# Multi-head cross-attention with a null key, then a feed-forward block

A Trainium2 kernel in raw Bass, and a series of changes to it. Each change is traced through the code, then its result is given.

The kernel handles sixteen heads as eight pairs; each pair runs four query blocks of 512 queries over thirteen key tiles, giving 52 steps in 26 cycles of two. For each step the scalar engine (even steps) or the vector engine (odd steps) seeds `ps_s[0]` or `ps_s[1]` with the block's `shift`, the tensor engine adds the scores, and the scalar engine writes the `Exp` into one of eight `prob` ring slots. The tensor engine multiplies `prob` with the values into `ps_o`, while GpSimd, the vector engine and the tensor engine share the softmax sums according to `sums_of`, `BY_VECTOR` and `BY_TENSOR`. `plan_pair` spreads the maxima, the next pair's projections and the small jobs over the cycles, and the small jobs use the `ps_o` bank that is idle. Counting semaphores such as `p_made`, `x_free`, `sums_p` and `y_job_made` order all engines.

## The inputs

The reference program's inputs, by name, type and shape:

~~~text
x: float32 [1, 2048, 256]
ctx_768: float32 [1, 1601, 192]
mask_BxS2_bf1: bool [1, 1601]
L0_xattn_g_norm: float32 [256]
L0_xattn_null_kv: float32 [2, 64]
L0_xattn_Wq: float32 [256, 1024]
L0_xattn_Wkv: float32 [192, 2048]
L0_xattn_Wout: float32 [1024, 256]
L0_xattn_g_out: float32 [256]
L0_ffn_k0: bool [512, 1024]
L0_ffn_k1: bool [1024, 1024]
L0_ffn_k2: bool [1024, 256]
L0_ffn_s0: float32 []
L0_ffn_s1: float32 []
L0_ffn_s2: float32 []
~~~

## The kernel

This version passes the check below. Parts that the changes do not touch are left out, as marked.

~~~python
from contextlib import ExitStack
import concourse.bass as bass
from concourse import mybir
F32 = mybir.dt.float32
F32R = mybir.dt.float32r
U8 = mybir.dt.uint8
ALU = mybir.AluOpType
ACT = mybir.ActivationFunctionType
AX = mybir.AxisListType
P = 128
SEQ, DIM = 2048, 256
CTX, CDIM = 1601, 192
HEADS, HD = 16, 64
INNER = HEADS * HD
PAIRS = HEADS // 2
QT = SEQ // P
QB, QW = 4, 512
DC = DIM // P
KEYS = CTX + 1
KT = (KEYS + P - 1) // P
KPAD = KT * P
NULL_TILE, NULL_ROW = CTX // P, CTX % P
CAUG = CDIM + 2
C1 = CAUG - P
KCH = KPAD // 4
MXW = 512
MXF = KEYS // MXW
MXR = KEYS - MXF * MXW
MXJ = 4 * MXF + 1
QH = QT // 2
SW = QW // 2
FF = 1024
FK = FF // P
EPS = 1e-5
SCALE = float(HD) ** -0.5
MASKED = -30000.0
STEPS = QB * KT
CYCLES = STEPS // 2
RING = 8
S_BUFS = 2
BY_VECTOR = {QB * PAIRS - 2: (2, 3, 4, 5), QB * PAIRS - 1: (5, 6, 7, 8)}
BY_TENSOR = {b: (12,) for b in range(QB * PAIRS - 1)} | {QB * PAIRS - 1: (11, 12)}
assert STEPS % 2 == 0 and (STEPS - RING // 2) % RING == 0
assert MXF == 3 and 0 < MXR and MXR % 2 == 0 and 4 * MXR <= 512 and KPAD % 4 == 0
CT_N = (KT + 1) // 2
XT_N = QT // 2
V_BESIDE_K = [0, 2, 2, 3]
K_AT, Q_AT, MX_AT, L_AT, C_AT = (4, 5, 6, 10), (11, 14, 18, 19), (22, 3, 9, 16), (9, 15, 22, 2), (17, 18)
RECIP_AT = (11, 17, 24, 4)
HEAD_SA = 8
def plan_pair(first, last):
    plan = [{"pre": [], "post": [], "C": [], "spare": []} for _ in range(CYCLES)]
    stream = [(0, qb, j) for qb in range(1, QB) for j in range(MXJ)][HEAD_SA:]
    if not last:
        stream += [(1, 0, j) for j in range(MXJ)] + [(1, 1, j) for j in range(HEAD_SA)]
    x = 0
    for c in range(CYCLES):
        for where in ("pre", "post"):
            if x < len(stream):
                plan[c][where].append((x, stream[x]))
                x += 1
    y = 0
    for c in range(CYCLES):
        jobs = []
        if not last:
            jobs += [("K", 1, i) for i in range(4) if K_AT[i] == c] + [("Q", 1, i) for i in range(4) if Q_AT[i] == c]
        for qb in range(QB):
            if MX_AT[qb] == c and not (last and qb == 0):
                jobs.append(("MX", 1 if qb == 0 else 0, qb))
            if L_AT[qb] == c and not (first and qb == QB - 1):
                jobs.append(("L", -1 if qb == QB - 1 else 0, qb))
        for job in jobs:
            assert c not in (0, 7, 13, 20)
            plan[c]["spare"].append((y, job))
            y += 1
        if last and c in C_AT:
            assert x >= len(stream)
            plan[c]["C"].append((x, C_AT.index(c)))
            x += 1
    return plan, x, y
PLAN_FIRST, X_FIRST, Y_FIRST = plan_pair(True, False)
PLAN, X_PAIR, Y_PAIR = plan_pair(False, False)
PLAN_LAST, X_LAST, Y_LAST = plan_pair(False, True)
assert X_FIRST == X_PAIR
def plan_head():
    values = iter([("V", h, part) for h in range(2 * KT) for part in range(2)])
    order = [("CT", i) for i in range(CT_N)]
    for c in range(4):
        order += [("K", c)] + [next(values) for _ in range(V_BESIDE_K[c])]
    def queries(c):
        return [("XT", 2 * c), next(values), ("XT", 2 * c + 1), next(values), ("Q", c), next(values)]
    for c in range(4):
        order += queries(c)
    for j in range(MXJ):
        order += [("SA", 0, j), next(values)]
    for j in range(HEAD_SA):
        order += [("SA", 1, j), next(values)]
        if j == 0:
# ... lines 99 to 101 left out
    for job in order:
        if job[0] in ("CT", "XT", "V"):
            out.append((None, job))
        elif job[0] == "SA":
            out.append((x, job))
            x += 1
# ... lines 108 to 111 left out
HEAD, HEAD_X, HEAD_Y = plan_head()
def spare_bank(c):
    ended = sum(c > (KT * (qb + 1) - 1) // 2 + 1 for qb in range(QB - 1))
    return 1 - ended % 2, ended
def y_before(plan, step):
    return sum(len(plan[i]["spare"]) for i in range(step // 2 + 1))
def sums_of(b):
    order = [kt for kt in range(KT) if kt not in BY_VECTOR.get(b, ()) + BY_TENSOR.get(b, ())]
    return order + ["D"] if b in BY_VECTOR and b < QB * PAIRS - 1 else order
def sums_until(b):
    return 1 + sum(len(sums_of(a)) - 1 for a in range(b))
def freed_by(b, kt):
    return sums_until(b) + max(sums_of(b).index(kt), 1)
def sums_job(plan, dn, qb):
    return next(y for at in plan for y, job in at["spare"] if job == ("L", dn, qb))
def steps_of_bank(r, b):
    return (KT * b + 1 - r) // 2
# ... lines 129 to 138 left out
ROOT, ORDER = plan_chain()
CHAIN_N = len(ORDER)
def rows(g):
    return slice(HD * g, HD * g + HD)
def quarter(q):
    return slice(32 * q, 32 * q + 32)
def xattn_ffn_kernel(nc, x, ctx_in, mask, g_norm, null_kv, wq, wkv, wout, g_out, k0, k1, k2, s0, s1, s2, out):
    v_dram = nc.dram_tensor("v_scratch", [PAIRS, P, KT, P], F32, kind="Internal").ap()
    o_dram = nc.dram_tensor("o_scratch", [PAIRS, P, SEQ], F32, kind="Internal").ap()
    s_dram = nc.dram_tensor("s_scratch", [PAIRS, QB, 2, QW], F32, kind="Internal").ap()
    m_dram = nc.dram_tensor("m_scratch", [PAIRS, QB, 2, QW], F32, kind="Internal").ap()
    r_dram = nc.dram_tensor("r_scratch", [PAIRS, QB, 2, QW], F32, kind="Internal").ap()
    with ExitStack() as es:
        def psum(name, shape):
            return es.enter_context(nc.psum_tensor(name, shape, F32))
        def sem(name):
            return es.enter_context(nc.semaphore(name))
# ... lines 156 to 201 left out
        end_early = at[""]
        prob = sb("prob", [P, RING, 2, QW])
        end_head = at[""]
        vp1 = sb("vp1", [P, KT, P])
        at["vp0"] = at[""]
        vp = [sb("vp0", [P, KT, P]), vp1]
        acc = [sb(f"acc{r}", [P, 2, QW]) for r in range(2)]
        end_all = at[""]
        assert end_all <= nc.sbuf_usable_end, end_all
# ... lines 211 to 324 left out
        def is_first(pair):
            return isinstance(pair[0], int) and pair[0] == 0
        def x_count(j, pair):
            if pair is None:
                return j
            return X_PAIR * pair[0] + HEAD_X + j
        def head_x(j):
            return ps_s[0] if j % 2 else ps_x
        def y_count(j, pair):
            if pair is None:
                return j
            if is_first(pair):
                return HEAD_Y + j
            return Y_PAIR * pair[0] + (HEAD_Y + Y_FIRST - Y_PAIR) + j
        def y_bank(c, j, pair):
            return ps_o[j % 2] if pair is None else ps_o[spare_bank(c)[0]]
        def slot(u, s):
            return (STEPS * u + s) % RING
        FIRST_PAIR, LAST_PAIR = (0, 0, 0), (PAIRS - 1, (PAIRS - 1) // 2, (PAIRS - 1) % 2)
# ... lines 344 to 353 left out
        def turns_before(b):
            return 0 if isinstance(b, int) and b == 0 else 8 * b - 4
        def blocks(n, qb):
            return QB * n + qb
# ... lines 358 to 363 left out
        def _(sp):
# ... lines 365 to 373 left out
            def load_x(c):
                sp.dma_start(xs[:, 4 * c:4 * c + 4, :], x[0, c * QW:(c + 1) * QW, :].rearrange("(t p) d -> p t d", p=P)).then_inc(ld_x[c], 16)
# ... lines 376 to 391 left out
            def store_v(kt):
                sp.wait_ge(vh_free, 2 * (kt + 1))
                sp.dma_start(v_dram[:, :, kt, :].rearrange("r p d -> p r d"),
                             vsb[kt % 2][:, :].rearrange("p (r d) -> p r d", d=P)).then_inc(v_stored[kt % 2], 16)
# ... lines 396 to 406 left out
            def set_shift(n, qb):
                store_shift(n, qb)
                spread_shift(n, qb)
# ... lines 410 to 427 left out
            def store_o(n, qb):
                sp.wait_ge(norm_done, blocks(n, qb) + 1)
                sp.dma_start(o_dram[n, :, qb * QW:(qb + 1) * QW], o_sb[qb % 2][:, :]).then_inc(o_stored[qb % 2], 16)
            stores = 1
            for _, job in HEAD:
                if job[0] == "V" and job[1] % 2 and job[2]:
                    store_v(job[1] // 2)
                    stores += 1
                    if stores == 1:
                        spread_shift(0, 0)
                elif job[0] == "MX":
                    store_shift(0, 0)
                    stores = 0
# ... lines 441 to 443 left out
            def load_ot(b):
                sp.dma_start(otb[:, :, :], o_dram[:, :, bass.ds(b * QW, QW)].rearrange("k p q -> p k q")).then_inc(ot_loaded, 16)
            def body(pair, plan, first, last):
                n, half, u = pair
                nn, nhalf, nu = after(pair)
                if not last:
                    sp.wait_ge(q_lo, QB * (n + 1))
                    sp.wait_ge(k_lo, 4 * (n + 1))
                    load_pair_weights(sp, nn, nu)
                if not first:
                    store_o(n - 1, 2)
                    sp.wait_ge(pv_done, RING + STEPS * n)
                if not last:
                    sp.dma_start(vp[nu][:, :, :], v_dram[nn]).then_inc(v_loaded[nu], 16)
                if not first:
                    store_sums(n - 1, 3)
                    spread_sums(n - 1, 3)
                set_shift(n, 1)
                if not first:
                    store_rec(n - 1, 3)
                    spread_rec(n - 1, 3)
                    store_o(n - 1, 3)
                store_sums(n, 0)
                spread_sums(n, 0)
                set_shift(n, 2)
                store_rec(n, 0)
                spread_rec(n, 0)
                store_o(n, 0)
                if last:
                    sp.wait_ge(o_stored[0], 16 * (2 * PAIRS - 1))
                    load_ot(0)
                store_sums(n, 1)
                spread_sums(n, 1)
                set_shift(n, 3)
                store_rec(n, 1)
                spread_rec(n, 1)
                store_o(n, 1)
                if last:
                    sp.wait_ge(y0_var, 2)
                    sp.wait_ge(o_stored[1], 16 * (2 * PAIRS - 1))
                    load_ot(1)
                store_sums(n, 2)
                spread_sums(n, 2)
                if not last:
                    set_shift(nn, 0)
                store_rec(n, 2)
                spread_rec(n, 2)
                if last:
                    store_o(n, 2)
                    store_sums(n, 3)
                    spread_sums(n, 3)
                    store_rec(n, 3)
                    spread_rec(n, 3)
                    store_o(n, 3)
# ... lines 498 to 514 left out
        def _(gp):
# ... lines 516 to 539 left out
            def add(n, u, qb, i):
                b = blocks(n, qb)
                a = acc[qb % 2][:, :, :]
                kt = sums_of(b)[i]
                if kt == "D":
                    gp.wait_ge(sums_d, 2 * list(BY_VECTOR).index(b) + 2)
                    term = acc_d[:, :, :]
                else:
                    gp.wait_ge(p_made, S_BUFS + STEPS * n + KT * qb + kt + 1)
                    term = prob[:, slot(u, KT * qb + kt), :, :]
                gp.wait_ge(sums_p, sums_until(b) + i - 1)
                so_far = prob[:, slot(u, KT * qb), :, :] if i == 1 else a
                gp.tensor_tensor(a, so_far, term, ALU.add).then_inc(sums_p, 1)
            def normalise_o(n, qb):
# ... lines 554 to 565 left out
            def body(pair, plan, first, last):
                n, half, u = pair
                for qb in range(QB):
                    order = sums_of(blocks(n, qb))
                    for i in range(1, len(order)):
                        if last and qb == 2 and order[i] == 11:
                            root_of_block_0(0)
                        if last and qb == 3 and order[i] == 9:
                            root_of_block_0(1)
                        add(n, u, qb, i)
                        if qb == 0 and i == 1 and not first:
                            normalise_o(n - 1, 2)
                    if qb == 0 and not first:
                        normalise_o(n - 1, 3)
                    if qb:
                        if qb < 3:
                            normalise_o(n, qb - 1)
# ... lines 583 to 599 left out
        def _(act):
            act.sem_inc(p_made, S_BUFS)
            act.sem_inc(f_free, 3)
            def spare(c, j, job, pair):
                at = y_count(j, pair)
                ps = y_bank(c, j, pair)
                if job[0] in "KQ":
# ... lines 607 to 611 left out
                    else:
                        cols = slice(job[2] * QW, (job[2] + 1) * QW)
                        act.activation(qh[nu][:, cols], ps[:, :], ACT.Copy).then_inc(q_hi, 1)
                elif job[0] == "MX":
                    _, dn, qb = job
                    n = 0 if pair is None else pair[0] + dn
# ... lines 618 to 654 left out
            for n, job in HEAD:
                if job[0] == "CT":
# ... lines 657 to 662 left out
                    if i >= CT_N - 2:
                        root()
                elif job[0] == "XT":
                    t = 2 * job[1]
                    i = CT_N + job[1]
                    act.wait_ge(tr_made, i + 1)
                    for c in range(DC):
                        copied = act.activation(xT[:, c, t * P:(t + 2) * P], ps_tr[i % 2][:, c * 2 * P:(c + 1) * 2 * P],
                                                ACT.Copy, scale=gcol[:, c:c + 1])
                    copied.then_inc(tr_free, 1)
                elif job[0] == "V":
                    if job[2]:
                        evac_v(job[1])
                elif job[0] != "SA":
                    spare(0, n, ("MX", 0, 0) if job[0] == "MX" else (job[0], 0, job[1]), None)
                    if job in (("K", 1), ("K", 2)):
                        root()
                    if job == ("K", 3):
                        act.wait_ge(gcol_made, 1)
            def load_ffn_weights(i):
                if i == 0:
                    act.wait_ge(k_lo, 4 * PAIRS)
                    act.wait_ge(q_lo, QB * PAIRS)
                    act.dma_start(k1raw[:, :, :], k1.rearrange("(c p) n -> p c n", p=P)).then_inc(ld_raw, 16)
                elif i == 1:
                    act.dma_start(k0raw[:, :, :], k0.rearrange("(c p) n -> p c n", p=P)).then_inc(ld_raw, 16)
                elif i == 2:
                    act.dma_start(k2raw[:, :, :], k2.rearrange("(c p) n -> p c n", p=P)).then_inc(ld_raw, 16)
                elif i == 3:
                    act.dma_start(wo_sb[:, :, :], wout.rearrange("(c p) n -> p c n", p=P)).then_inc(ld_wo, 16)
                else:
                    act.dma_start(gout[:, :], g_out.unsqueeze(0).broadcast_to([P, DIM])).then_inc(ld_gout, 16)
            def last_sums():
                act.wait_ge(y_job_made, y_count(Y_LAST, LAST_PAIR) + 1)
                act.wait_ge(s_stored, 32 * (QB * PAIRS - 1))
                act.activation(s_sb[:, :], ps_last[:, 0:SW], ACT.Copy).then_inc(s_copied, 1)
            def scale_block_0(r, tiles):
                act.wait_ge(y0_root, 4 * (r + 1))
                for t in tiles:
                    act.activation(y0[:, t, :], (xres if r else y0)[:, t, :], ACT.Identity, bias=y0nm[r][:, t:t + 1],
                                   scale=y0rs[r][:, t:t + 1]).then_inc(y0_scaled, 1)
            def seed(n, s):
                qb, kt = s // KT, s % KT
                if kt < S_BUFS:
                    act.wait_ge(shift_set[qb], 16 * (n + 1))
                if n or s:
                    act.wait_ge(p_made, STEPS * n + s + 1)
                else:
                    act.wait_ge(x_free, HEAD_X)
                act.activation(ps_s[0][:, :, :], shift[qb % 2][:, :, :], ACT.Copy).then_inc(seeded[0], 1)
            def body(pair, plan, first, last):
                n, half, u = pair
                if first:
                    seed(0, 0)
                for c in range(CYCLES):
                    for s in (2 * c, 2 * c + 1):
                        kt = s % KT
                        act.wait_ge(s_made, STEPS * n + s + 1)
                        if s >= RING or not first:
                            old = s - RING if s >= RING else s - RING + STEPS
                            m = n if s >= RING else n - 1
                            act.wait_ge(pv_done, STEPS * n + s + 1)
                            b = blocks(m, old // KT)
                            if old % KT in BY_VECTOR.get(b, ()):
                                act.wait_ge(sums_d, 2 * list(BY_VECTOR).index(b) + 2)
                            elif old % KT in BY_TENSOR.get(b, ()):
                                act.wait_ge(y_job_made, y_count(sums_job(plan, m - n, old // KT), pair) + 1)
                            else:
                                act.wait_ge(sums_p, freed_by(b, old % KT))
                        act.activation(prob[:, slot(u, s), :, :], ps_s[s % S_BUFS][:, :, :], ACT.Exp,
                                       bias=keybias[:, kt:kt + 1], scale=SCALE).then_inc(p_made, 1)
                    if c < CYCLES - 1:
                        seed(n, 2 * c + 2)
                    elif not last:
                        seed(n + 1, 0)
                    if c == K_AT[0] and first:
                        for r in range(2):
                            act.wait_ge(v_stored[r], 16 * ((KT + 1 - r) // 2))
                    if c == 0 and not first:
                        copy_o(n - 1, QB - 1, False)
                    for qb in range(QB - 1):
                        if c == (KT * (qb + 1) - 1) // 2 + 1:
                            copy_o(n, qb, first)
                    for j, job in plan[c]["spare"]:
                        spare(c, j, job, pair)
                    if n == PAIRS - 2 and c >= 21:
                        load_ffn_weights(c - 21)
                    if last and c == 1:
                        act.wait_ge(pv_done, RING + STEPS * n)
                        act.dma_start(xres[:, :, :], x[0].rearrange("(t p) d -> p t d", p=P)).then_inc(ld_res, 16)
                    if last and 6 <= c < 6 + FK:
                        act.wait_ge(ld_raw, 48)
                        act.activation(w1[c - 6][:, :], k1raw[:, c - 6, :], ACT.Identity, bias=minus_one[:, :], scale=2.0).then_inc(w1_made, 1)
                    if last and c in (19, 20):
                        scale_block_0(0, range(2 * c - 38, 2 * c - 36))
                    if last and c in (23, 24):
                        scale_block_0(1, range(2 * c - 46, 2 * c - 44))
                if last:
                    for h in range(2):
                        act.wait_ge(t_made, 2 * h + 2)
                        act.activation(yhi[:, :, 2 * h * P:(2 * h + 2) * P], ps_x[:, h, :].rearrange("p (c q) -> p c q", c=DC),
                                       ACT.Copy).then_inc(yhi_made, 2)
                    copy_o(n, QB - 1, False)
                    last_sums()
            act.activation(preload[:, 1:2], epscol[:, :], ACT.Exp)
            act.wait_ge(keybias_made, 2)
            pair_loop(act, body)
            def round_y(b, t):
                act.wait_ge(t_made, turns_before(b) + t + 1)
                act.activation(yhi[:, :, t * P:(t + 1) * P], ps_t[t % 2][:, 0:DIM].rearrange("p (c q) -> p c q", c=DC),
                               ACT.Copy).then_inc(yhi_made, 1)
            def chain(b, k):
                if 4 <= k < 8:
                    round_y(b, k - 4)
            def relu(b, j, scale):
                act.wait_ge(f_made, 18 * b + j + 1)
                act.wait_ge(h_free, 16 * b + j + 1)
                if j % 2:
                    act.activation((h0hi if j < 8 else h1hi)[:, j % 8, :], ps_f[j % 3], ACT.Relu, scale=scale)
                act.activation(hf[j % 2][:, :], ps_f[j % 3], ACT.Relu, scale=scale).then_inc(h_made, 1)
                act.wait_ge(h_made, 16 * b + j + 1)
                act.sem_inc(f_free, 1)
# ... lines 785 to 810 left out
        def _(dve):
# ... lines 812 to 828 left out
            for i in range(CT_N):
                if 2 * i == NULL_TILE:
                    dve.wait_ge(ld_ctx[2], 16)
                elif 2 * i % (NULL_TILE // 2) == 0:
                    dve.wait_ge(ld_ctx[4 * i // NULL_TILE], 16)
                for kt in range(2 * i, min(2 * i + 2, KT)):
# ... lines 835 to 852 left out
            def rest_of_keys(c, j, pair):
                nxt, _, nu = after(pair)
                cols = slice(c * KCH, (c + 1) * KCH)
                ps = y_bank(K_AT[c], j, pair)
                dve.wait_ge(k_hi, 4 * nxt + c + 1)
                dve.tensor_tensor(kl[nu][:, cols], ps[:, 0:KCH], kh[nu][:, cols].bitcast(F32), ALU.subtract).then_inc(k_lo, 1)
                dve.wait_ge(k_lo, 4 * nxt + c + 1)
                dve.sem_inc(y_job_free, 1)
            def rest_of_queries(c, j, pair):
                nxt, _, nu = after(pair)
                cols = slice(c * QW, (c + 1) * QW)
                ps = y_bank(Q_AT[c], j, pair)
                dve.wait_ge(q_hi, QB * nxt + c + 1)
                dve.tensor_tensor(ql[nu][:, cols], ps[:, :], qh[nu][:, cols].bitcast(F32), ALU.subtract).then_inc(q_lo, 1)
                dve.wait_ge(q_lo, QB * nxt + c + 1)
                dve.sem_inc(y_job_free, 1)
            def maxima(j, job, pair, ps):
                dn, qb, i = job
                at = x_count(j, pair)
                if i == 0 and pair is not None or qb:
                    dve.wait_ge(mx_made, blocks(0 if pair is None else pair[0] + dn, qb))
                dve.wait_ge(x_made, at + 1)
                if i < MXJ - 1:
                    dve.reduce_max(mxh[:, :, i // MXF, i % MXF], ps[:, :, 0:MXW], AX.X).then_inc(x_free, 1)
                else:
                    dve.reduce_max(mxh[:, :, :, MXF], ps[:, :, 0:4 * MXR].rearrange("p g (t k) -> p g t k", k=MXR), AX.X).then_inc(x_free, 1)
                if i == MXJ - 1:
                    dve.wait_ge(x_free, at + 1)
                    if pair is None:
                        dve.wait_ge(init, 6)
                    dve.reduce_max(mx[:, qb % 2, 0:8], mxh[:, :, :, :].rearrange("p g t k -> p (g t) k"), AX.X).then_inc(mx_made, 1)
# ... lines 884 to 895 left out
            def add_four(n, u, qb):
                b = blocks(n, qb)
                tiles = BY_VECTOR[b]
                first = slot(u, KT * qb + tiles[0])
                dve.wait_ge(p_made, S_BUFS + STEPS * n + KT * qb + tiles[-1] + 1)
                if b == QB * PAIRS - 1:
                    dve.wait_ge(sums_p, sums_until(b))
                for g in range(2):
                    dve.reduce_sum(acc_d[:, g, :], prob[:, first:first + 4, g, :].rearrange("p r q -> p q r"), AX.X).then_inc(sums_d, 1)
            def statistics_of_block_0(i, j):
                at = x_count(j, LAST_PAIR)
# ... lines 907 to 918 left out
            statistics(0)
            statistics(1)
            normalise(0)
            normalise(1)
            beside_k = {0: lambda: statistics(2), 1: lambda: statistics(3), 2: lambda: normalise(2), 3: lambda: normalise(3)}
            for j, job in HEAD:
                if job[0] == "K":
                    rest_of_keys(job[1], j, None)
                    beside_k[job[1]]()
                elif job[0] == "Q":
                    rest_of_queries(job[1], j, None)
                elif job[0] == "SA":
                    maxima(j, (0,) + job[1:], None, head_x(j))
            def attn_block_0():
                dve.wait_ge(y0_scaled, 4)
                dve.wait_ge(ld_gout, 16)
                dve.wait_ge(ld_res, 16)
                dve.tensor_tensor(y0[:, :, :], y0[:, :, :], gout[:, :].unsqueeze(1).broadcast_to([P, 4, DIM]), ALU.mult).then_inc(y0_step, 1)
                dve.wait_ge(y0_step, 5)
                dve.tensor_tensor(xres[:, 0:4, :], xres[:, 0:4, :], y0[:, :, :], ALU.add).then_inc(y0_step, 1)
                dve.wait_ge(y0_step, 6)
                for t in range(4):
                    dve.bn_stats(y0st[:, t, :], xres[:, t, :]).then_inc(y0_stats, 1)
                dve.wait_ge(y0_stats, 8)
                for t in range(4):
                    got = dve.bn_aggr(y0mv[1][:, t, :], y0st[:, t, :])
                got.then_inc(y0_var, 1)
            def split_small_weights():
                dve.wait_ge(ld_raw, 48)
                dve.wait_ge(ld_g, 48)
                dve.wait_ge(pv_done, RING + STEPS * (PAIRS - 1))
                dve.tensor_scalar(s2x8[:, :], scol[:, 2:3], 8.0, None, ALU.mult).then_inc(s2_made, 1)
                for q in range(4):
                    cols = slice(q * DIM, (q + 1) * DIM)
                    dve.tensor_tensor(w0[:, :, cols], k0raw[:, 0:DC, cols], k0raw[:, DC:2 * DC, cols], ALU.subtract).then_inc(w0_made, 1)
            def seed(n, s):
                qb, kt = s // KT, s % KT
                if kt < S_BUFS:
                    dve.wait_ge(shift_set[qb], 16 * (n + 1))
                if n or s > 1:
                    dve.wait_ge(p_made, STEPS * n + s + 1)
                else:
                    dve.wait_ge(vh_free, 2 * KT)
                dve.tensor_copy(ps_s[1][:, :, :], shift[qb % 2][:, :, :]).then_inc(seeded[1], 1)
            def body(pair, plan, first, last):
                n, half, u = pair
                if first:
                    seed(0, 1)
                for c in range(CYCLES):
                    for j, job in plan[c]["pre"]:
                        maxima(j, job, pair, ps_x)
                    for j, job in plan[c - 1]["spare"] if c else []:
                        if job[0] == "K":
                            rest_of_keys(job[2], j, pair)
                        elif job[0] == "Q":
                            rest_of_queries(job[2], j, pair)
                    for j, job in plan[c]["post"]:
                        maxima(j, job, pair, ps_x)
                    if c < CYCLES - 1:
                        seed(n, 2 * c + 3)
                    elif not last:
                        seed(n + 1, 1)
                    if last and c == C_AT[0]:
                        add_four(n, u, 2)
                    for j, i in plan[c]["C"]:
                        statistics_of_block_0(i, j)
                    for qb in range(QB):
                        if RECIP_AT[qb] == c and not (first and qb == 3):
                            invert(n - 1 if qb == 3 else n, qb, first and qb == 0)
                    if last and c == 18:
                        split_small_weights()
                    if last and c == 20:
                        attn_block_0()
                    if last and c == 24:
                        add_four(n, u, 3)
            pair_loop(dve, body)
            def chain(b, k):
                base = CHAIN_N * (b - 1)
                def step(instruction, key):
                    instruction.then_inc(cstep, 1)
                    dve.wait_ge(cstep, base + ORDER[key])
                if k < 4:
                    i = k
                    dve.wait_ge(c_made, 4 * (b - 1) + i + 1)
                    step(dve.bn_stats(cst[i % 2][:, 0, :], ps_c[i % 2][:, 0:DIM]), ("A1", i))
                    dve.sem_inc(stood, 1)
                    dve.bn_aggr(cmv[i % 2][:, 0, :], cst[i % 2][:, 0, :]).then_inc(cv_made, 1)
                if 1 <= k < 5:
                    i = k - 1
                    dve.wait_ge(crs_made, 8 * (b - 1) + ROOT[("A", i)] + 1)
                    dve.tensor_scalar(attn[i % 2][:, :], ps_c[i % 2][:, 0:DIM], cmv[i % 2][:, 0, 0:1], crs[i % 2][:, 0:1],
                                      ALU.subtract, ALU.mult).then_inc(c_free, 1)
                    dve.wait_ge(c_free, 2 + 4 * (b - 1) + i + 1)
                    step(dve.tensor_tensor(attn[i % 2][:, :], attn[i % 2][:, :], gout[:, :], ALU.mult), ("B2", i))
                    xr = xres[:, bass.ds(4 * b + i, 1), :].rearrange("p a d -> p (a d)")
                    step(dve.tensor_tensor(xr, xr, attn[i % 2][:, :], ALU.add), ("B3", i))
                    dve.sem_inc(stood, 1)
                    step(dve.bn_stats(cst[i % 2][:, 1, :], xr), ("B4", i))
                    dve.sem_inc(stood, 1)
                    dve.bn_aggr(cmv[i % 2][:, 1, :], cst[i % 2][:, 1, :]).then_inc(cv_made, 1)
                if 2 <= k < 6:
                    i = k - 2
                    dve.wait_ge(crs_made, 8 * (b - 1) + ROOT[("B", i)] + 1)
                    xr = xres[:, bass.ds(4 * b + i, 1), :].rearrange("p a d -> p (a d)")
                    if i >= 2:
                        dve.wait_ge(t_made, turns_before(b) + i - 1)
                    dve.tensor_scalar(ysb[i % 2][:, :], xr, cmv[i % 2][:, 1, 0:1], crs[i % 2][:, 1:2],
                                      ALU.subtract, ALU.mult).then_inc(y_made, 1)
                if 4 <= k < 8:
# ... lines 1028 to 1084 left out
        def _(pe):
# ... lines 1086 to 1103 left out
            def maxima(j, job, pair, ps):
                dn, qb, i = job
                n, _, u = pair if pair is not None and dn == 0 else after(pair)
                if i == 0:
                    pe.wait_ge(q_hi, QB * n + qb + 1)
                if i == 0 and qb == 0:
                    pe.wait_ge(k_hi, 4 * (n + 1))
                if i < MXJ - 1:
                    qt, chunk = 4 * qb + i // MXF, i % MXF
                    for g in range(2):
                        last = pe.matmul(ps[:, g, 0:MXW], qh[u][rows(g), qt * P:(qt + 1) * P],
                                         kh[u][rows(g), chunk * MXW:(chunk + 1) * MXW], start=True, stop=True)
                else:
                    for t in range(4):
                        for g in range(2):
                            last = pe.matmul(ps[:, g, t * MXR:(t + 1) * MXR], qh[u][rows(g), (4 * qb + t) * P:(4 * qb + t + 1) * P],
                                             kh[u][rows(g), MXF * MXW:KEYS], start=True, stop=True)
                last.then_inc(x_made, 1)
# ... lines 1122 to 1131 left out
            def spare(c, j, job, pair):
                at = y_count(j, pair)
                ps = y_bank(c, j, pair)
                if pair is None:
                    if at == 0:
                        pe.wait_ge(m13_made, 1)
                        pe.wait_ge(gcol_made, 1)
                    elif job[0] == "MX":
                        pe.wait_ge(y_job_free, at)
                    elif at >= 2:
                        pe.wait_ge(y_job_free, at - 1)
                else:
                    pe.wait_ge(y_job_free, at)
                    ended = spare_bank(c)[1]
                    if not (is_first(pair) and ended <= 0):
                        pe.wait_ge(o_copied, QB * pair[0] + ended)
                if job[0] == "K":
                    nxt, nhalf, nu = after(pair)
                    i = job[2]
                    if i == 0:
                        pe.wait_ge(w_loaded[nu], 48 * (nhalf + 1))
                        if pair is None:
                            pe.wait_ge(ld_null_k, 32)
                    cols = slice(i * KCH, (i + 1) * KCH)
                    for g in range(2):
                        pe.matmul(ps[rows(g), 0:KCH], wkp0[nu][:, rows(g)], cT0[:, cols], start=True, stop=False)
                    for g in range(2):
                        last = pe.matmul(ps[rows(g), 0:KCH], wkp1[nu][:, rows(g)], cT1[:, cols], start=False, stop=True)
                    last.then_inc(y_job_made, 1)
                elif job[0] == "Q":
                    i = job[2]
                    if pair is None:
                        pe.wait_ge(tr_free, CT_N + 2 * i + 2)
                    cols = slice(i * QW, (i + 1) * QW)
                    for k in range(DC):
                        for g in range(2):
                            last = pe.matmul(ps[rows(g), :], wqp[:, k, rows(g)], xT[:, k, cols], start=(k == 0), stop=(k == DC - 1))
                    last.then_inc(y_job_made, 1)
                elif job[0] == "MX":
                    _, dn, qb = job
                    n = 0 if pair is None else pair[0] + dn
                    pe.wait_ge(mx_made, blocks(n, qb) + 1)
                    if pair is None:
                        pe.wait_ge(init, 6)
                    pe.matmul(ps[0:HD, 0:P], mx[:, qb % 2, :], ident[:, :], start=True, stop=True).then_inc(y_job_made, 1)
                else:
                    _, dn, qb = job
                    sums(ps, pair[0] + dn, qb)
            def sums(ps, n, qb):
                b = blocks(n, qb)
                terms = [prob[:, slot(n % 2, KT * qb + kt), :, :] for kt in BY_TENSOR.get(b, ())] + [acc[qb % 2]]
                for i, term in enumerate(terms):
                    if i == len(terms) - 1:
                        pe.wait_ge(sums_p, sums_until(b + 1))
                    for q in range(4):
                        cols = slice(q % 2 * SW, (q % 2 + 1) * SW)
                        last = pe.matmul(ps[quarter(q), 0:SW], ones[:, 0:32], term[:, q // 2, cols], start=(i == 0), stop=(i == len(terms) - 1))
                last.then_inc(y_job_made, 1)
            for n, job in HEAD:
                if job[0] == "CT":
                    i = job[1]
                    if i == 0:
                        pe.wait_ge(flag_made, 1)
                    pe.wait_ge(ctx_masked, i + 1)
                    if i >= 2:
                        pe.wait_ge(tr_free, i - 1)
                    for k in range(min(2, KT - 2 * i)):
                        pe.transpose(ps_tr[i % 2][:, k * P:(k + 1) * P], ctxA[:, 2 * i + k, 0:P], ident[:, :])
                        last = pe.transpose(ps_tr[i % 2][0:C1, (2 + k) * P:(3 + k) * P], ctxA[:, 2 * i + k, P:CAUG], ident[:, :])
                    last.then_inc(tr_made, 1)
                    if i == CT_N - 1:
                        pe.wait_ge(tr_free, CT_N)
                elif job[0] == "XT":
                    t = 2 * job[1]
                    i = CT_N + job[1]
                    if t % 4 == 0:
                        pe.wait_ge(ln_out, t + 4)
                    pe.wait_ge(tr_free, i - 1)
                    for c in range(DC):
                        for k in range(2):
                            last = pe.transpose(ps_tr[i % 2][:, (2 * c + k) * P:(2 * c + k + 1) * P],
                                                xs[:, t + k, c * P:(c + 1) * P], ident[:, :])
                    last.then_inc(tr_made, 1)
                elif job[0] == "V":
                    project_v(*job[1:])
                elif job[0] == "SA":
                    if n == 1:
                        pe.wait_ge(tr_free, CT_N + XT_N)
                    if n >= 2:
                        pe.wait_ge(x_free, n - 1)
                    maxima(n, (0,) + job[1:], None, head_x(n))
                else:
                    spare(0, n, ("MX", 0, 0) if job[0] == "MX" else (job[0], 0, job[1]), None)
            pe.wait_ge(vh_free, 2 * KT)
            pe.wait_ge(tr_free, CT_N + XT_N)
            def scores(n, u, s):
                qb, kt = s // KT, s % KT
                qs, ks = slice(qb * QW, (qb + 1) * QW), slice(kt * P, (kt + 1) * P)
# ... lines 1230 to 1235 left out
            def values(n, u, s, plan, pair):
# ... lines 1237 to 1242 left out
                for g in range(2):
                    last = pe.matmul(ps_o[qb % 2][rows(g), :], vp[u][:, kt, rows(g)], prob[:, slot(u, s), g, :],
                                     start=(kt == 0), stop=(kt == KT - 1))
                last.then_inc(pv_done, 1)
            def last_sums(u):
                b = QB * PAIRS - 1
                pe.wait_ge(sums_p, sums_until(b + 1))
                pe.wait_ge(sums_d, 4)
                terms = [acc[(QB - 1) % 2], acc_d] + [prob[:, slot(u, STEPS - KT + kt), :, :] for kt in BY_TENSOR[b]]
                for i, term in enumerate(terms):
                    for q in range(4):
                        cols = slice(q % 2 * SW, (q % 2 + 1) * SW)
                        last = pe.matmul(ps_last[quarter(q), 0:SW], ones[:, 0:32], term[:, q // 2, cols], start=(i == 0), stop=(i == len(terms) - 1))
                last.then_inc(y_job_made, 1)
            def turn_block_0():
# ... lines 1258 to 1264 left out
            def body(pair, plan, first, last):
                n, half, u = pair
                pe.wait_ge(k_lo, 4 * (n + 1))
                pe.wait_ge(q_lo, QB * (n + 1))
                for c in range(CYCLES):
                    for j, job in plan[c]["pre"]:
                        pe.wait_ge(x_free, x_count(j, pair))
                        maxima(j, job, pair, ps_x)
                    scores(n, u, 2 * c)
                    scores(n, u, 2 * c + 1)
                    for j, job in plan[c]["post"]:
                        pe.wait_ge(x_free, x_count(j, pair))
                        maxima(j, job, pair, ps_x)
                    for j, i in plan[c]["C"]:
                        attn_out_0(i, j)
                    if c:
                        if c == 1:
                            pe.wait_ge(v_loaded[u], 16 * (half + 1))
                        for s in (2 * c - 2, 2 * c - 1):
                            values(n, u, s, plan, pair)
                    elif not first:
                        for s in (STEPS - 2, STEPS - 1):
                            values(n - 1, 1 - u, s, plan, pair)
                    for j, job in plan[c]["spare"]:
                        spare(c, j, job, pair)
                if last:
                    turn_block_0()
                    for s in (STEPS - 2, STEPS - 1):
                        values(n, u, s, plan, pair)
                    last_sums(u)
# ... lines 1295 to 1325 left out
            def w0_at(k):
                return w0[:, k, :]
            def w1_at(k):
                return w1[k][:, :]
            def w2_at(k):
                return w2[:, k, :]
            def first_tiles(b):
                pe.wait_ge(y_split, 4 * b + 4)
                for m in range(2):
                    layer(b, m, w0_at, m, yhi, ylo, DC)
# ... lines 1336 to 1365 left out
_INS = ["x", "ctx_768", "mask_BxS2_bf1", "L0_xattn_g_norm", "L0_xattn_null_kv", "L0_xattn_Wq", "L0_xattn_Wkv",
        "L0_xattn_Wout", "L0_xattn_g_out", "L0_ffn_k0", "L0_ffn_k1", "L0_ffn_k2", "L0_ffn_s0", "L0_ffn_s1", "L0_ffn_s2"]
def kernel(**inputs):
# ... lines 1369 to 1373 left out
    for name in _INS:
# ... lines 1375 to 1378 left out
        args.append(nc.dram_tensor(f"in_{name}", a.shape, mybir.dt.from_np(a.dtype), kind="ExternalInput").ap())
    out = nc.dram_tensor("out", (1, SEQ, DIM), F32, kind="ExternalOutput").ap()
# ... lines 1381 to 1384 left out
~~~

## The check

Each version is built for the chip and then run in the instruction-level simulator with its race detector on. The run must end, and the outputs must be finite and agree with the reference within bounds. A version can fail by a data race (a PSUM bank conflict among them), a semaphore race, a deadlock, NaN or inf, wrong values, a read of memory that it has not written, or a refusal by the build. The simulator fills memory that was never written with NaN and refuses most reads of bytes that still belong to an earlier tile.

## Change 1, to the kernel above

~~~diff
--- before.py
+++ after.py
@@ -725,7 +725,7 @@
                             b = blocks(m, old // KT)
                             if old % KT in BY_VECTOR.get(b, ()):
                                 act.wait_ge(sums_d, 2 * list(BY_VECTOR).index(b) + 2)
-                            elif old % KT in BY_TENSOR.get(b, ()):
+                            elif old % KT in BY_TENSOR[b]:
                                 act.wait_ge(y_job_made, y_count(sums_job(plan, m - n, old // KT), pair) + 1)
                             else:
                                 act.wait_ge(sums_p, freed_by(b, old % KT))
@@ -1179,7 +1179,7 @@
                     sums(ps, pair[0] + dn, qb)
             def sums(ps, n, qb):
                 b = blocks(n, qb)
-                terms = [prob[:, slot(n % 2, KT * qb + kt), :, :] for kt in BY_TENSOR.get(b, ())] + [acc[qb % 2]]
+                terms = [prob[:, slot(n % 2, KT * qb + kt), :, :] for kt in BY_TENSOR[b]] + [acc[qb % 2]]
                 for i, term in enumerate(terms):
                     if i == len(terms) - 1:
                         pe.wait_ge(sums_p, sums_until(b + 1))
~~~

The change replaces `BY_TENSOR.get(b, ())` with `BY_TENSOR[b]` in the scalar engine's ring-slot wait and in the tensor engine's `sums`. Two things are to be checked: whether `BY_TENSOR` holds a key for every `b` that the slot wait computes from `m` and `old`, and whether `sums` is called only with blocks that `BY_TENSOR` lists, including those reached with `dn` of -1.

`blocks(n, qb)` is `QB * n + qb`; with eight pairs the blocks are 0 to 31. `BY_TENSOR` takes keys 0 to 30 from `range(QB * PAIRS - 1)` and key 31 from the second dictionary. In the slot wait, `s >= RING` gives `m` = `n` and `old` from 0 to 43, so `b` lies within 0 to 31. For `s` below 8, `old` runs from 44 to 51, `old // KT` is 3 and `m` is `n - 1`; `not first` keeps `n` at 1 or more, so `b` runs from 3 to 27. `freed_by` walks `range(b)`, so `b` is a plain integer, and each value is a key.

`sums` is entered only for `L` jobs. `plan_pair` makes them with `dn` = 0 for `qb` 0 to 2, which are blocks up to 30, and with `dn` = -1 for `qb` 3 unless `first`, which are blocks 3 to 27. Block 31 goes to `last_sums`, which already indexes `BY_TENSOR[b]`. No lookup misses, and each returns the tuple that `.get` returned, so waits and matmuls stay the same.

Verdict: it passes the check.

Result: the version passed the check.

## Change 2, to the kernel above

~~~diff
--- before.py
+++ after.py
@@ -39,15 +39,15 @@
 RING = 8
 S_BUFS = 2
 BY_VECTOR = {QB * PAIRS - 2: (2, 3, 4, 5), QB * PAIRS - 1: (5, 6, 7, 8)}
-BY_TENSOR = {b: (12,) for b in range(QB * PAIRS - 1)} | {QB * PAIRS - 1: (11, 12)}
+BY_TENSOR = {QB * PAIRS - 1: (11, 12)}
 assert STEPS % 2 == 0 and (STEPS - RING // 2) % RING == 0
 assert MXF == 3 and 0 < MXR and MXR % 2 == 0 and 4 * MXR <= 512 and KPAD % 4 == 0
 CT_N = (KT + 1) // 2
 XT_N = QT // 2
 V_BESIDE_K = [0, 2, 2, 3]
-K_AT, Q_AT, MX_AT, L_AT, C_AT = (4, 5, 6, 10), (11, 14, 18, 19), (22, 3, 9, 16), (9, 15, 22, 2), (17, 18)
+K_AT, Q_AT, MX_AT, L_AT, C_AT = (3, 5, 6, 8), (11, 12, 16, 19), (23, 4, 10, 17), (9, 15, 22, 2), (17, 18)
 RECIP_AT = (11, 17, 24, 4)
-HEAD_SA = 8
+HEAD_SA = 6
 def plan_pair(first, last):
     plan = [{"pre": [], "post": [], "C": [], "spare": []} for _ in range(CYCLES)]
     stream = [(0, qb, j) for qb in range(1, QB) for j in range(MXJ)][HEAD_SA:]
~~~

The change leaves `BY_TENSOR` only the last block, shifts entries of `K_AT`, `Q_AT` and `MX_AT`, and lowers `HEAD_SA` to 6. Two things are to be checked: whether each `MX` job still follows the last `maxima` of its block in the shifted stream, and whether tile 12's `prob` slots are released through `sums_p` and `freed_by` before reuse and without a circular wait.

With `HEAD_SA` = 6 the stream opens at job 6 of block 1 and places two jobs per cycle. Block 1 ends at index 6, cycle 3; block 2 at 19, cycle 9; block 3 at 32, cycle 16; the next pair's block 0 at 45, cycle 22. The `MX` jobs sit at 4, 10, 17 and 23, each one cycle later, and wait for `mx_made` at `blocks(n, qb) + 1`. The sixteen spare jobs have distinct cycles, none of them 0, 7, 13 or 20. Each `MX` follows its block.

For blocks 0 to 30 `sums_of` now contains tile 12, and `sums` adds only `acc`. Tile 12 is step 13`qb` + 12, and its slot is rewritten eight steps later. That `Exp` waits for `freed_by(b, 12)`, the `sums_p` count after GpSimd's add of that tile: index 12, or 8 in block 30. The add needs an `Exp` eight steps older and the add before it, which the slot one step earlier already awaits, and it precedes the next block's adds, on which later slots already wait, so no circle forms. The `L` jobs at 9, 15, 22 and 2 come three cycles after their tile 12 and wait for `sums_p` at `sums_until(b + 1)`, so the sums are complete.

Verdict: it passes the check.

Result: the version passed the check.

## Change 3, to the kernel above

~~~diff
--- before.py
+++ after.py
@@ -963,7 +963,7 @@
             def body(pair, plan, first, last):
                 n, half, u = pair
                 if first:
-                    seed(0, 1)
+                    seed(0, 0)
                 for c in range(CYCLES):
                     for j, job in plan[c]["pre"]:
                         maxima(j, job, pair, ps_x)
~~~

The change makes the vector engine's opening call in `body` `seed(0, 0)` instead of `seed(0, 1)`. Two things are to be checked: whether step 0 leads that engine's `seed` to the `vh_free` and `shift_set[qb]` waits that the first write of `ps_s[1]` needs, and whether the `shift[qb % 2]` copied is the one that belongs to step 1.

In the vector engine's `seed`, `s` enters through `qb`, `kt`, the test `if n or s > 1:` and the `p_made` count inside it. For `s` = 0, `kt` is 0, below `S_BUFS` = 2, so `shift_set[0]` is awaited at 16; for `s` = 1, `kt` is 1 and the wait is the same. Neither 0 nor 1 exceeds 1 and `n` is 0, so the `else` branch is taken: `vh_free` at `2 * KT` = 26. This test differs from the scalar engine's `if n or s:`, which separates 0 from 1. The first write of `ps_s[1]` keeps both its waits.

`qb` is `0 // 13` = 0 for step 0 and `1 // 13` = 0 for step 1, so `shift[0]` is copied either way. Step 1 lies in block 0 and its `Exp` reads `ps_s[1]`, so this is the shift that belongs to it. The destination `ps_s[1]` and the increment of `seeded[1]` are written as constants and do not depend on `s`. The next call, in cycle 0, is still `seed(0, 3)`. The emitted waits, copy and count are those that step 1 needs.

Verdict: it passes the check.

Result: the version passed the check.

## Change 4, to the kernel above

~~~diff
--- before.py
+++ after.py
@@ -975,9 +975,9 @@
                     for j, job in plan[c]["post"]:
                         maxima(j, job, pair, ps_x)
                     if c < CYCLES - 1:
-                        seed(n, 2 * c + 3)
+                        seed(n, 2 * c + 2)
                     elif not last:
-                        seed(n + 1, 1)
+                        seed(n + 1, 0)
                     if last and c == C_AT[0]:
                         add_four(n, u, 2)
                     for j, i in plan[c]["C"]:
~~~

The change lowers by one the step that the vector engine passes to `seed` inside the cycle loop and at its end. Two things are to be checked: whether the block computed from that step gives `ps_s[1]` the `shift` of the step that will use it, and whether the `p_made` wait holds the write until the scalar engine's last `Exp` read of `ps_s[1]` has finished.

The vector engine fills `ps_s[1]`, which serves odd steps, so in cycle `c` it prepares step `2c + 3`. The argument is now `2c + 2`, and `qb` is `s // 13`. In cycle 5 that gives `12 // 13` = 0 for step 13, which opens block 1, and in cycle 18 it gives 2 for step 39, which opens block 3. Those two steps receive the preceding block's `shift`; this is one fault, first met in cycle 5.

`p_made` starts at `S_BUFS` = 2, so after the `Exp` of step k it stands at 52n + k + 3. The wait is now for 52n + 2c + 3, reached by step `2c`, whose `Exp` reads `ps_s[0]`. The reader of `ps_s[1]` is step `2c + 1`, and it is no longer covered. Already in cycle 0 of the first pair the wait is for 3: step 0 satisfies it, and the `tensor_copy` may write `ps_s[1]` while step 1's `Exp` reads it. The `x_made` waits of that cycle follow matmuls, not that read. The race comes five cycles before the first wrong shift.

Verdict: it fails with a data race.

Result: the version failed with a data race.

~~~text
PsumBankConflict: PSUM bank conflict (core 0): DVE WRITE(ps_s1) and the earlier Activation READ(ps_s1) both use PSUM bank 2, partitions 0-31, and nothing orders them: the earlier instruction is Activation instruction #74 and engine DVE is only synchronized with Activation instructions through #73. Two engines may not access one 2048-byte PSUM bank within the same 32-partition quadrant at the same time, reads included and whether or not their bytes overlap (here partitions 0-127 on Activation and 0-127 on DVE): the bank is one single-ported RAM per partition and the hardware does not arbitrate. On trn2 the NEFF runs to completion and NRT reports TRAINIUM_NC_ERROR_TYPE_PSUM_COLLISION (NRT_EXEC_COMPLETED_WITH_ERR, code 1004), a colliding read can return corrupted data and a colliding Activation or DVE write is mostly dropped; measured for every pairing of a PE write, an Activation read or write and a DVE read or write in one block, clean across quadrants and across banks. Order the two with a semaphore wait, or put them on different banks. (neuron-cc's scheduler fences such pairs, in a pass concourse does not run; Tile serializes the accesses to each PSUM bank.)
[cut]
~~~

## Change 5, to the kernel above

~~~diff
--- before.py
+++ after.py
@@ -732,9 +732,9 @@
                         act.activation(prob[:, slot(u, s), :, :], ps_s[s % S_BUFS][:, :, :], ACT.Exp,
                                        bias=keybias[:, kt:kt + 1], scale=SCALE).then_inc(p_made, 1)
                     if c < CYCLES - 1:
-                        seed(n, 2 * c + 2)
+                        seed(n, 2 * c + 3)
                     elif not last:
-                        seed(n + 1, 0)
+                        seed(n + 1, 1)
                     if c == K_AT[0] and first:
                         for r in range(2):
                             act.wait_ge(v_stored[r], 16 * ((KT + 1 - r) // 2))
~~~

The change raises by one the step that the scalar engine passes to `seed` inside the cycle loop and at its end. Two things are to be checked: whether the higher `p_made` count is reached by `Exp` instructions already issued ahead of the wait, and whether `s // KT` selects the `shift` of the block whose scores are accumulated in `ps_s[0]`, also at block ends.

After the `Exp` of step k, `p_made` stands at 52n + k + 3, because it starts at `S_BUFS` = 2. With `s` = `2c + 3` the scalar engine waits for 52n + 2c + 4, reached by step `2c + 1`. That `Exp` was issued in the same cycle ahead of the call, so the count arrives, and step `2c`, the reader of `ps_s[0]`, has finished as well. The call at the pair's end asks for 52n + 54, which step 51 gives. This wait holds.

`ps_s[0]` serves even steps, so the write in cycle `c` belongs to step `2c + 2`, yet `qb` now comes from `2c + 3`. In cycle 5 `13 // 13` = 1, while step 12 is the last tile of block 0; in cycle 18 `39 // 13` = 3, while step 38 ends block 2. Both steps are seeded from `shift[1]`, which holds the shifts of other queries. A shift cancels between `ps_o` and the sums only if all 13 tiles of a block share it; here tile 12 has a different one. In every pair, blocks 0 and 2 weight that tile wrongly against the other twelve.

Verdict: it gives wrong values.

Result: the version gave wrong values.

~~~text
output 0 (1, 2048, 256): relative error 1.831e-01 (under 2e-2 is asked for); farthest at (0, 1308, 17): -3.6451168060302734 for 1.9786174297332764
~~~
